# A change to a kernel

A Trainium2 kernel in raw Bass. Each change is traced through the code before it is run; then its result is given, and at the end why.

## The inputs

From the reference program:

~~~python
kernel_name = 'mk_perceiver_d2_seqx_r8_ce5e40'
~~~

The reference program's inputs, by name, type and shape:

~~~text
x: float32 [8, 64, 256]
ctx_2048: float32 [8, 128, 256]
L0_xattn_Wq: float32 [256, 256]
L0_xattn_bq: float32 [256]
L0_xattn_Wkv: float32 [256, 512]
L0_xattn_bkv: float32 [512]
L0_xattn_Wp: float32 [256, 256]
L0_xattn_bp: float32 [256]
L0_attn_Wq: float32 [256, 2048]
L0_attn_Wk: float32 [256, 2048]
L0_attn_Wv: float32 [256, 2048]
L0_attn_Wo: float32 [2048, 256]
L0_attn_lambda_init: float32 [16]
L0_ffn_w_gate: float32 [256, 8]
L0_ffn_w_gate_up: float32 [8, 256, 256]
L0_ffn_w_down: float32 [8, 128, 256]
L0_ffn_w_sh_gate_up: float32 [256, 1024]
L0_ffn_w_sh_down: float32 [512, 256]
L1_xattn_q_w: float32 [256, 2048]
L1_xattn_q_b: float32 [2048]
L1_xattn_k_w: float32 [256, 2048]
L1_xattn_k_b: float32 [2048]
L1_xattn_v_w: float32 [256, 2048]
L1_xattn_v_b: float32 [2048]
L1_xattn_ki_w: float32 [256, 2048]
L1_xattn_ki_b: float32 [2048]
L1_xattn_vi_w: float32 [256, 2048]
L1_xattn_vi_b: float32 [2048]
L1_xattn_o_w: float32 [2048, 256]
L1_xattn_o_b: float32 [256]
L1_xattn_nq_s: float32 [2048]
L1_xattn_nkt_s: float32 [2048]
L1_xattn_nki_s: float32 [2048]
L1_attn_W_latent: float32 [256, 128]
L1_attn_b_latent: float32 [128]
L1_attn_W_d: float32 [256, 2048]
L1_attn_b_d: float32 [2048]
L1_attn_W_proj: float32 [2048, 256]
L1_attn_b_proj: float32 [256]
L1_ffn_Wg: float32 [8, 256]
L1_ffn_w1: float32 [8, 704, 256]
L1_ffn_w3: float32 [8, 704, 256]
L1_ffn_w2: float32 [8, 256, 704]
~~~

## The kernel

This version passes the check below. Parts that the changes do not touch are left out, as marked.

~~~python
from contextlib import ExitStack
import numpy as np
import concourse.bass as bass
from concourse import mybir
ALU = mybir.AluOpType
ACT = mybir.ActivationFunctionType
AX = mybir.AxisListType
F32 = mybir.dt.float32
F32R = mybir.dt.float32r
BF16 = mybir.dt.bfloat16
I16 = mybir.dt.int16
P = 128
D = 256
C2 = D // P
B, T = 8, 64
NT = B * T // P
NTOK = B * T
S = 128
NKT = B
H = 16
HD0 = 16
HW = 64
HD = 128
E0, E1 = 8, 8
CH0 = 12
CH1 = 11
ROUND = 12582912.0
LN255 = float(np.log(255.0))
# ... lines 29 to 35 stand in the diff
L1A = (60, 8, 512, 512)
L1F = (68, 44, 512, 256)
QB, KB, VB, NQ, NK, DB = 0, 16, 32, 48, 64, 80
LB, XVB = 96, 97
NVEC = 99
R_BQ, R_BK, R_BP, R_OB, R_PB, R_LB, R_LAM = 0, D, 2 * D, 3 * D, 4 * D, 5 * D, 5 * D + HD
# ... lines 42 to 50 left out
def build(nc, x_in, ctx_in, w_x0, w_l0a, w_l0f, w_l1p, w_l1x, w_l1a, w_l1f, gates, vecs, rows, ident_in, mask_in, rope_in, rotm_in, wl_in, out):
    with ExitStack() as top:
        def sem(name):
            return top.enter_context(nc.semaphore(name))
        def sb(name, shape, dt=F32, ctx=top):
            return ctx.enter_context(nc.sbuf_tensor(name, shape, dt))
        ps = top.enter_context(nc.psum_tensor("ps", [P, 8, 512], F32))
# ... lines 58 to 70 left out
        vec = sb("vec", [P, NVEC])
# ... lines 72 to 78 left out
        raw = sb("raw", [P, 2, 1024])
# ... lines 80 to 83 left out
        ctx = sb("ctx", [P, NKT, D])
# ... lines 85 to 90 left out
        lam = sb("lam", [P, H])
# ... lines 92 to 98 left out
        wl = sb("wl", [P, C2, HD])
        wl_hi = sb("wl_hi", [P, C2, HD], F32R)
        wl_lo = sb("wl_lo", [P, C2, HD], F32R)
        loaded = [sem("ctx_loaded"), sem("ident_loaded"), sem("x_loaded"), sem("wkv_loaded"), sem("wqp_loaded"), sem("row_loaded")]
        set_up = sem("set_up")
        passed_pool, passed_pe = sem("passed_pool"), sem("passed_pe")
        ct_t, ct_hi_done, ct_lo_done, wx_split = sem("ct_t"), sem("ct_hi_done"), sem("ct_lo_done"), sem("wx_split")
        consts = sem("consts")
        a_loaded = [sem("a_loaded_0"), sem("a_loaded_1")]
        b_loaded = [sem("b_loaded_0"), sem("b_loaded_1")]
        a_hi, b_hi = sem("a_hi"), sem("b_hi")
        a_split, b_split = sem("a_split"), sem("b_split")
# ... lines 111 to 122 stand in the diff
        stored = sem("stored")
        def mm3(o, a, b, start, stop, **kw):
            nc.tensor.matmul(o, a[0], b[0], start=start, stop=False, **kw)
            nc.tensor.matmul(o, a[0], b[1], start=False, stop=False, **kw)
            return nc.tensor.matmul(o, a[1], b[0], start=False, stop=stop, **kw)
        def xt(c, lo, n):
            return xt_hi[:, c, lo:lo + n], xt_lo[:, c, lo:lo + n]
        def wa(u, lo, n):
            return wa_hi[:, u, lo:lo + n], wa_lo[:, u, lo:lo + n]
        def wb(u, lo, n, k0=0, k1=P):
            return wb_hi[k0:k1, u, lo:lo + n], wb_lo[k0:k1, u, lo:lo + n]
# ... lines 134 to 159 stand in the diff
            cols = slice(0, stage[2]) if part == "a" else slice(stage[2], stage[2] + stage[3])
            dst, loaded_, done, used = (wa_hi, a_loaded, a_hi, a_used) if part == "a" else (wb_hi, b_loaded, b_hi, b_used)
            act.wait_ge(loaded_[u], 16 * ((stride // 2) * i + k // 2) + 16)
            if old:
                act.wait_ge(used, n - 1)
            nc.scalar.activation(dst[:, u, 0:cols.stop - cols.start], raw[:, u, cols], ACT.Copy).then_inc(done, 1)
        def lo_part(pool, part, i, k, stage, stride=2):
            n, u = stride * i + k, k % 2
            cols = slice(0, stage[2]) if part == "a" else slice(stage[2], stage[2] + stage[3])
            hi, lo, ready, done = (wa_hi, wa_lo, a_hi, a_split) if part == "a" else (wb_hi, wb_lo, b_hi, b_split)
            w = cols.stop - cols.start
            pool.wait_ge(ready, n + 1)
            nc.gpsimd.tensor_tensor(lo[:, u, 0:w], raw[:, u, cols], hi[:, u, 0:w].bitcast(F32), ALU.subtract).then_inc(done, 1)
        def next_part(f, eng, i, u, stage, following, lead=1):
            n = 2 * i + u + lead if isinstance(i, int) else 0
            if n < stage[1] or (n == stage[1] and following):
                f(eng, "a", i, stage[0] + u + lead, following if n == stage[1] else stage)
# ... lines 177 to 184 left out
        def lo_parts(pool, stage, following, lead=1):
            def step(i, u):
                lo_part(pool, "b", i, stage[0] + u, stage)
                next_part(lo_part, pool, i, u, stage, following, lead)
            peeled(pool, stage[1], step)
# ... lines 190 to 213 left out
        def ln_dve_split(dve, n):
            for j in range(2):
                bank, hi, lo = ln_views(j)
# ... lines 217 to 221 left out
        def ln_pool(pool, n):
            for k in range(2):
                pool.wait_ge(ln_step, LNS * (2 * n + k + 1))
                cols = slice(2 * k, 2 * k + 2)
# ... lines 226 to 234 left out
        def ln_act(act, n):
            for j in range(2):
                bank, hi, _ = ln_views(j)
# ... lines 238 to 241 left out
        def y_start(off):
            src = twice(off) if off is not None else zero[:, :].broadcast_to([1, 512])
            for k in range(2):
                nc.tensor.matmul(ps[:, 6 + k, :], ones[0:1, :], src, start=True, stop=False, skip_group_check=True)
        def y_tile(t, o, w, first=False, final=False):
# ... lines 247 to 250 left out
        def y_add(o, w, first=False, final=False):
# ... lines 252 to 261 left out
        def flat(ap):
            return ap.rearrange("p a b -> p (a b)")
# ... lines 264 to 266 left out
        acc = sb("acc", [P, 1536], ctx=mc)
        m0 = ExitStack()
        wx = sb("wx", [P, C2, 1024], ctx=m0)
        wx_hi = sb("wx_hi", [P, C2, 1024], F32R, m0)
# ... lines 271 to 274 left out
        kres = sb("kres", [P, NKT, D], ctx=m0)
# ... lines 276 to 280 left out
        vr = sb("vr", [P, C2], ctx=m0)
        q_rep = sb("q_rep", [P, NT, (H + 2) * HW], BF16, m0)
        k_rep = sb("k_rep", [P, NKT, (H + 2) * HW], BF16, m0)
        vti = sb("vti", [P, C2, B * S], BF16, m0)
        vi = sb("vi", [P, NKT, D], BF16, m0)
        qt = sb("qt", [P, 2, NTOK], BF16, m0)
        kt = sb("kt", [P, 2, B * S], BF16, m0)
        ei = flat(kres[:]).bitcast(I16).rearrange("p (r n) -> p r n", r=RING)
        pt = flat(vf[:]).bitcast(BF16).rearrange("p (r n) -> p r n", r=RING)
        kb = sb("kb", [P, D], ctx=m0)
        nm = sb("nm", [P, 3], ctx=m0)
        nb = sb("nb", [P, 3], ctx=m0)
        sums = sb("sums", [P, 2, 8], ctx=m0)
        rs = sb("rs", [P, 8], ctx=m0)
        m0.close()
# ... lines 296 to 304 stand in the diff
        top8 = sb("top8", [P, NT, 8], ctx=m2)
        rep = sb("rep", [P, NT, 16], ctx=m2)
        sel = sb("sel", [P, NT, 8], ctx=m2)
        sh = sb("sh", [P, NT, 8], ctx=m2)
# ... lines 309 to 316 left out
        kst = sb("kst", [P, H, B * S], ctx=m3)
        qst = sb("qst", [P, H, NTOK], ctx=m3)
        nqk = sb("nqk", [P, H], ctx=m3)
        m3.close()
        sq = flat(soft[:])
        rq = flat(xn[:, 0:2, :])
        rk = flat(xn[:, 2:4, :]).rearrange("p (g k) -> p g k", g=4)
# ... lines 324 to 335 left out
        qn = sb("qn", [P, 2, NTOK], ctx=mu)
        kn = sb("kn", [P, 2, B * S], ctx=mu)
# ... lines 338 to 341 left out
        def setup_sync(sp):
            sp.dma_start(ctx[:], ctx_in).then_inc(loaded[0], 16)
            sp.dma_start(ident[:], ident_in).then_inc(loaded[1], 16)
            sp.dma_start(wx[:, :, D:3 * D], w_x0[:, :, D:3 * D]).then_inc(loaded[3], 16)
            sp.dma_start(row[:], rows).then_inc(loaded[5], 16)
            sp.dma_start(x[:], x_in).then_inc(loaded[2], 16)
# ... lines 348 to 352 left out
        def clear_idle(eng, buf, signal):
            heads = buf[:, :, 0:H * HW].rearrange("p t (h w) -> p t h w", w=HW)
            eng.memset(heads[:, :, :, 3 * HD0:HW], 0.0).then_inc(signal, 1)
            eng.memset(buf[:, :, H * HW:(H + 2) * HW], 0.0).then_inc(signal, 1)
# ... lines 357 to 365 left out
        def l0x_pe_before(pe):
# ... lines 367 to 374 left out
            nc.tensor.matmul(ps[:, 0, 0:D], ones[0:1, :], row[:, R_BK:R_BK + D], start=True, stop=True).then_inc(x0["kb"], 1)
            pe.wait_ge(x0["wk_lo"], 1)
            pe.wait_ge(ct_lo_done, 1)
            for j in range(2):
# ... lines 379 to 383 left out
                last.then_inc(x0["mm"], 1)
            pe.wait_ge(x0["kbe"], 1)
            ln_pe(pe, 0)
            def values(m):
                for j in range(2):
                    for c in range(C2):
                        cols = slice(2 * D + m * P, 2 * D + (m + 1) * P)
                        last = mm3(ps[:, VBANK[m][0] + j, :], (wx_hi[:, c, cols], wx_lo[:, c, cols]),
                                   (ct_hi[:, c, j * 512:(j + 1) * 512], ct_lo[:, c, j * 512:(j + 1) * 512]), c == 0, c == 1)
                last.then_inc(x0["mm"], 1)
            pe.wait_ge(wx_split, 1)
            values(0)
            pe.wait_ge(ln_lo, 2)
            pe.wait_ge(wx_split, 2)
            for k in range(2):
                nc.tensor.matmul(ps[:, k, :], ones[0:1, :], twice(R_BQ), start=True, stop=False, skip_group_check=True)
                for t in (2 * k, 2 * k + 1):
                    for c in range(C2):
                        last = mm3(ps[:, k, (t % 2) * D:(t % 2 + 1) * D], xt(c, t * P, P), (wx_hi[:, c, 0:D], wx_lo[:, c, 0:D]),
                                   False, t % 2 == 1 and c == 1, skip_group_check=True)
            last.then_inc(x0["mm"], 1)
            pe.wait_ge(x0["ke"], 1)
            values(1)
            pe.wait_ge(x0["qrep"], 1)
# ... lines 408 to 414 stand in the diff
            pe.wait_ge(x0["vti"], 1)
            for k in range(NKT):
                for c in range(C2):
                    last = nc.tensor.transpose(bank_bf(6 + k // 4)[:, (k % 4) * D + c * P:(k % 4) * D + (c + 1) * P], vti[:, c, k * P:(k + 1) * P], ident_bf[:])
            last.then_inc(x0["vi_t"], 1)
            pe.wait_ge(x0["vi"], 1)
        def l0x_turn(pe, pair, u):
            for t in range(NT):
                nc.tensor.transpose(bank_bf(0)[:, t * P:(t + 1) * P], q_rep[:, t, bass.ds(pair * 2 * HW, P)], ident_bf[:])
            for t in range(NKT):
                last = nc.tensor.transpose(bank_bf(1)[:, t * P:(t + 1) * P], k_rep[:, t, bass.ds(pair * 2 * HW, P)], ident_bf[:])
            last.then_inc(x0["turn"], 1)
        UNITS, VL, TURN, OUT = NT * H, 5, 2, 4
        def slot(m):
            return flat(ps[:, 2 + 2 * (m % 3):4 + 2 * (m % 3), :])
        def exists(i, n):
            return not isinstance(i, int) or n >= 0
        def l0x_pe_unit(pe, n):
# ... lines 433 to 445 left out
            if n >= VL:
# ... lines 447 to 453 left out
                last.then_inc(x0["pv"], 1)
            if k == TURN and pair + 1 < H // 2:
                l0x_turn(pe, pair + 1, 1 - u)
        def l0x_pe(pe):
# ... lines 458 to 468 left out
            nc.tensor.matmul(ps[:, 1, 0:H], ones[0:1, :], row[:, R_LAM:R_LAM + H], start=True, stop=True).then_inc(l0["lam"], 1)
            y_start(R_BP)
            pe.wait_ge(x0["at_lo"], 2)
            for t in range(NT):
                for c in range(C2):
                    last = y_tile(t, xt(c, t * P, P), (wx_hi[:, c, 3 * D:], wx_lo[:, c, 3 * D:]), False, c == 1)
            last.then_inc(x0["y"], 1)
        def l0x_pool(pool):
            for k, n in ((2, 1), (0, 2), (3, 3)):
                pool.wait_ge(x0["wx_hi"], n)
                cols = slice(k * D, (k + 1) * D)
                nc.gpsimd.tensor_tensor(wx_lo[:, :, cols], wx[:, :, cols], wx_hi[:, :, cols].bitcast(F32), ALU.subtract).then_inc(wx_split, 1)
            qv = qf[:].rearrange("p t (h e) -> p (t h) e", e=HD0)
            pool.wait_ge(x0["q1"], 1)
            nc.gpsimd.tensor_tensor(qv, qv, qr[:].unsqueeze(2).broadcast_to([P, NT * H, HD0]), ALU.mult).then_inc(x0["q2"], 1)
            pool.wait_ge(x0["vr"], 1)
            nc.gpsimd.tensor_tensor(flat(vti[:]), flat(vf[:]), rnd[:, :].broadcast_to([P, C2 * B * S]), ALU.subtract).then_inc(x0["vti"], 1)
        def l0x_pool_units(pool):
            def unit(n):
                r = n % RING
                pool.wait_ge(turned_in[r], (n // RING + 1) * 16)
                if n >= RING:
                    pool.wait_ge(x0["pv"], n - RING + 1)
                nc.gpsimd.tensor_copy(pt[:, r, :], pti[:, r, :]).then_inc(x0["pt"], 1)
# ... lines 493 to 498 stand in the diff
                sp.wait_ge(x0["e"], n + 1)
                if n >= RING:
                    sp.wait_ge(x0["pt"], n - RING + 1)
                sp.dma_start_transpose(pti[:, r, :].rearrange("p (k q) -> p k q", q=P), ei[:, r, :]).then_inc(turned_in[r], 16)
        def l0x_act(act):
            act.wait_ge(loaded[3], 16)
            nc.scalar.activation(wx_hi[:, :, D:3 * D], wx[:, :, D:3 * D], ACT.Copy).then_inc(x0["wx_hi"], 1)
            act.wait_ge(ct_t, 1)
            for c in range(C2):
                last = nc.scalar.activation(ct_hi[:, c, :], flat(ps[:, 2 + 2 * c:4 + 2 * c, :]), ACT.Copy)
            last.then_inc(ct_hi_done, 1)
            act.wait_ge(x0["kb"], 1)
            nc.scalar.activation(kb[:], ps[:, 0, 0:D], ACT.Copy).then_inc(x0["kbe"], 1)
            act.wait_ge(loaded[4], 32)
            for k in (0, 3):
                nc.scalar.activation(wx_hi[:, :, k * D:(k + 1) * D], wx[:, :, k * D:(k + 1) * D], ACT.Copy).then_inc(x0["wx_hi"], 1)
            ln_act(act, 0)
            def values(c):
                act.wait_ge(x0["mm"], (3, 5)[c])
                nc.scalar.activation(vf[:, c, :], flat(ps[:, VBANK[c][0]:VBANK[c][1], :]), ACT.Identity, bias=vec[:, XVB + c:XVB + c + 1]).then_inc(x0["ve"], 1)
            def key_part(r, j, src):
                dst = k_rep[:, 4 * j:4 * j + 4, 0:H * HW].rearrange("p t (h w) -> p t h w", w=HW)[:, :, :, r * HD0:(r + 1) * HD0]
                nc.scalar.activation(dst, src[:, 4 * j:4 * j + 4, :].rearrange("p t (h e) -> p t h e", e=HD0), ACT.Copy).then_inc(x0["k1"] if r == 0 else x0["k2"], 1)
            act.wait_ge(consts, CONSTS)
            values(0)
            act.wait_ge(x0["mm"], 4)
            nc.scalar.activation(flat(qf[:]), flat(ps[:, 0:2, :]), ACT.Copy, scale=0.25).then_inc(x0["qe"], 1)
            for j in range(2):
                act.wait_ge(x0["kd"], j + 1)
                key_part(0, j, kf)
            values(1)
            for j in range(2):
                act.wait_ge(x0["kres"], j + 1)
                key_part(1, j, kres)
            def turned(pair, u):
                act.wait_ge(x0["turn"], pair + 1)
                nc.scalar.activation(qt[:, u, :], bank_bf(0)[:, 0:NTOK], ACT.Copy).then_inc(x0["qt"], 1)
# ... lines 536 to 543 left out
                nc.scalar.activation(ei[:, n % RING, :], slot(n), ACT.Exp, bias=nb[:, n % 3:n % 3 + 1],
                                     scale=qs[:, col:col + 1], accum_out=sums[:, u, k:k + 1]).then_inc(x0["e"], 1)
                if k == TURN and pair + 1 < H // 2:
                    turned(pair + 1, 1 - u)
# ... lines 548 to 553 stand in the diff
            act.wait_ge(l0["lam"], 1)
            nc.scalar.activation(lam[:], ps[:, 1, 0:H], ACT.Exp, scale=-1.0).then_inc(l0["lam"], 1)
# ... lines 556 to 562 stand in the diff
            nc.vector.tensor_tensor(wx_lo[:, :, D:2 * D], wx[:, :, D:2 * D], wx_hi[:, :, D:2 * D].bitcast(F32), ALU.subtract).then_inc(x0["wk_lo"], 1)
            dve.wait_ge(ct_hi_done, 1)
            for k in range(C2):
                last = nc.vector.tensor_tensor(ct_lo[:, k, :], flat(ps[:, 2 + 2 * k:4 + 2 * k, :]), ct_hi[:, k, :].bitcast(F32), ALU.subtract)
# ... lines 567 to 572 left out
            def amax(src, s):
                nc.vector.tensor_reduce(s, src, AX.X, ALU.max, apply_absolute_value=True).then_inc(step, 1)
                c.up()
            def scale_of(s, r, sem_done):
                dve.wait_ge(step, c.base + c.n)
                nc.vector.tensor_scalar(s, s, 1.0 / 127.0, 1e-8, ALU.mult, ALU.max).then_inc(step, 1)
# ... lines 579 to 582 left out
            def heads(ap, j):
# ... lines 584 to 586 left out
            for j in range(2):
                dve.wait_ge(x0["mm"], j + 1)
                dve.wait_ge(x0["kbe"], 1)
                nc.vector.tensor_tensor(kf[:, 4 * j:4 * j + 4, :], ps[:, 2 + 2 * j:4 + 2 * j, :].rearrange("p b (t d) -> p (b t) d", d=D),
                                        kb[:].unsqueeze(1).broadcast_to([P, 4, D]), ALU.add).then_inc(x0["ke"], 1)
                if j == 0:
                    ln_dve_split(dve, 0)
                dve.wait_ge(x0["ke"], j + 1)
                amax(heads(kf, j), ks[:, 4 * H * j:4 * H * (j + 1)])
            scale_of(ks[:], kr[:], step)
            for j in range(2):
                nc.vector.tensor_tensor(heads(kf, j), heads(kf, j), per_head(kr, j), ALU.mult).then_inc(step, 1)
                c.up()
            for j in range(2):
                dve.wait_ge(step, c.n - 1 + j)
                kj = kf[:, 4 * j:4 * j + 4, :].rearrange("p t d -> p (t d)")
                nc.vector.tensor_scalar(kj, kj, ROUND, ROUND, ALU.add, ALU.subtract).then_inc(x0["kint"], 1)
            for j in range(2):
                dve.wait_ge(x0["kint"], j + 1)
                nc.vector.tensor_tensor(heads(kf, j), heads(kf, j), per_head(ks, j), ALU.mult).then_inc(x0["kd"], 1)
# ... lines 607 to 617 left out
                nc.vector.tensor_tensor(by_tile(kres, j), by_tile(kf, j), key_part(0, j), ALU.subtract).then_inc(x0["kres"], 1)
# ... lines 619 to 627 left out
                nc.vector.tensor_tensor(key_part(2, j), by_tile(kres, j), key_part(1, j), ALU.subtract).then_inc(x0["krep"], 1)
# ... lines 629 to 637 left out
            def outputs(pair, u):
                dve.wait_ge(x0["pv"], 8 * pair + 8)
# ... lines 640 to 645 left out
            def unit(n):
                k, pair, u = n % 8, n // 8, (n // 8) % 2
                if n < UNITS:
# ... lines 649 to 654 left out
                    nc.vector.tensor_scalar(nb[:, n % 3:n % 3 + 1], nm[:, n % 3:n % 3 + 1], qs[:, col:col + 1], LN255, ALU.mult, ALU.add).then_inc(x0["nb"], 1)
# ... lines 656 to 660 left out
            for n in range(UNITS + OUT + 1):
                unit(n)
                if n == VI_TURN:
                    dve.wait_ge(x0["vi_t"], 1)
                    nc.vector.tensor_copy(vi[:].rearrange("p k d -> p (k d)"), flat(ps[:, 6:8, :]).bitcast(BF16)).then_inc(x0["vi"], 1)
            for k in range(C2):
                dve.wait_ge(x0["at_hi"], k + 1)
                nc.vector.scalar_tensor_tensor(xt_lo[:, k, :], ps[:, 2 + k, :], vs[:, k:k + 1], xt_hi[:, k, :].bitcast(F32), ALU.mult, ALU.subtract).then_inc(x0["at_lo"], 1)
            lc = Count(0)
            dve.wait_ge(l0["lam"], 2)
            nc.vector.tensor_scalar(lam[:], lam[:], 1.0, None, ALU.add).then_inc(l0["dve"], 1)
            dve.wait_ge(l0["dve"], lc.up())
            nc.vector.reciprocal(lam[:], lam[:]).then_inc(l0["dve"], 1)
            dve.wait_ge(l0["dve"], lc.up())
            nc.vector.tensor_scalar(lam[:], lam[:], -1.0, None, ALU.mult).then_inc(l0["dve"], 1)
            dve.wait_ge(l0["dve"], lc.up())
            close_y(dve, 0, (x0["y"], 1))
        N1 = L0A[0]
        def by_batch(ap):
# ... lines 680 to 702 stand in the diff
                last = nc.tensor.transpose(ps[:, 3, g * P:(g + 1) * P], dd[:, u, g * P:(g + 1) * P], ident[:])
# ... lines 704 to 716 stand in the diff
            pe.wait_ge(l0["ke"], h + 1)
            apart(pe)
            for b in range(B):
                p, g = place(b)
                for f in range(2):
                    r = slice(T * f, T * f + T)
                    last = nc.tensor.matmul(ps[T * p:T * (p + 1), f, g * T:(g + 1) * T], qh[r, b * T:(b + 1) * T], kh[r, b * T:(b + 1) * T], start=True, stop=True)
            last.then_inc(l0["s"], 1)
        def l0a_out(pe, h, u, first=False, final=False):
# ... lines 726 to 762 stand in the diff
                act.wait_ge(l0["t"], h + 1)
# ... lines 764 to 799 stand in the diff
        def groups(ap, n=8):
            return ap.rearrange("p (g k) -> p g k", g=n)
        def wide(ap, n, k):
            return ap.unsqueeze(2).broadcast_to([P, n, k])
        def l0a_dve(dve):
            ln_dve(dve, 1)
            dve.wait_ge(la["whi"], 1)
            nc.vector.tensor_tensor(flat(wl_lo[:]), flat(wl[:]), flat(wl_hi[:]).bitcast(F32), ALU.subtract).then_inc(la["wlo"], 1)
            dve.wait_ge(ff["ghi"], 1)
            nc.vector.tensor_tensor(gate_lo[:].rearrange("p a b e -> p (a b e)"), gate[:].rearrange("p a b e -> p (a b e)"),
                                    gate_hi[:].rearrange("p a b e -> p (a b e)").bitcast(F32), ALU.subtract).then_inc(ff["glo"], 1)
# ... lines 811 to 822 stand in the diff
                dve.wait_ge(l0["se"], h + 1)
                nc.vector.tensor_reduce(mx[:], groups(st), AX.X, ALU.max).then_inc(l0["dve"], 1)
                dve.wait_ge(l0["dve"], c.up())
                nc.vector.tensor_tensor(groups(st), groups(st), wide(mx[:], 8, T), ALU.subtract).then_inc(l0["sh"], 1)
                dve.wait_ge(l0["e"], h + 1)
                nc.vector.tensor_reduce(sm[:], groups(pr[:, u, :]), AX.X, ALU.add).then_inc(l0["dve"], 1)
                dve.wait_ge(l0["dve"], c.up())
                nc.vector.reciprocal(rc[:], sm[:]).then_inc(l0["dve"], 1)
                dve.wait_ge(l0["dve"], c.up())
                nc.vector.tensor_scalar(rc[:, 4:8], rc[:, 4:8], lam[:, bass.ds(h, 1)], None, ALU.mult).then_inc(l0["dve"], 1)
                dve.wait_ge(l0["dve"], c.up())
                nc.vector.tensor_tensor(groups(pr[:, u, :]), groups(pr[:, u, :]), wide(rc[:], 8, T), ALU.mult).then_inc(l0["dve"], 1)
# ... lines 835 to 847 stand in the diff
        def route_pe(pe, k):
            for t in range(NT):
                for c in range(C2):
                    last = mm3(ps[:, 6, 8 * t:8 * t + 8], xt(c, t * P, P), (gate_hi[:, k, c, :], gate_lo[:, k, c, :]), c == 0, c == 1)
# ... lines 852 to 854 left out
        def route_act(act, k):
            act.wait_ge(ff["shift"], k + 1)
            nc.scalar.activation(sh[:], sh[:], ACT.Tanh).then_inc(ff["e"], 1)
        def route_dve(dve, k):
# ... lines 859 to 870 left out
            nc.vector.scalar_tensor_tensor(sh[:], wide(ssum[:], NT, 8), -0.5, lg[:, :, 0:8], ALU.mult, ALU.add).then_inc(ff["shift"], 1)
# ... lines 872 to 881 left out
            nc.vector.tensor_scalar(sh[:], sh[:], 1.0, 0.5, ALU.add, ALU.mult).then_inc(ff["comb"], 1)
            dve.wait_ge(ff["comb"], 2 * k + 1)
            nc.vector.tensor_tensor(comb[:, 0:8, :].rearrange("p e t -> p t e"), sel[:], sh[:], ALU.mult).then_inc(ff["comb"], 1)
        def ffn_up(pe, n, m, u):
            pe.wait_ge(a_split, n + 1)
# ... lines 887 to 892 left out
        def ffn_down(m, u, bank, r0, r1, first, final, closing=False):
# ... lines 894 to 1020 left out
            nc.vector.tensor_tensor(acc[:, 0:1024], acc[:, 0:1024], sq[:, 0:1024], ALU.add).then_inc(l1["acck"], 1)
# ... lines 1022 to 1029 left out
            nc.vector.tensor_scalar(kst[:, bass.ds(m, 1), :].rearrange("p a n -> p (a n)"), flat(ps[:, 2 * u:2 * u + 2, :]), vec[:, bass.ds(m + KB, 1)], None, ALU.add).then_inc(l1["kst"], 1)
# ... lines 1031 to 1071 left out
        def l1x_pe(pe):
# ... lines 1073 to 1081 left out
            pe.wait_ge(l1["accq"], H)
            pe.wait_ge(l1["acck"], H)
            pe.wait_ge(l1["qst"], H)
            for t in range(NKT + NT):
                last = nc.tensor.matmul(ps[:, 2, t:t + 1], acc[:, t * P:(t + 1) * P], ones[:, 0:1], start=True, stop=True)
            last.then_inc(l1["ms"], 1)
            pe.wait_ge(l1["diag"], 1)
            for k in range(3):
                nc.tensor.matmul(ps[:, 2 + k, :], ones[:, :], acc[:, k * 512:(k + 1) * 512], start=True, stop=True).then_inc(l1["ms"], 1)
            pe.wait_ge(l1["rk"], 1)
            pe.wait_ge(l1["placed"], 1)
# ... lines 1093 to 1105 left out
            with pe.Fori(2, H // 2) as i:
# ... lines 1107 to 1114 left out
            elif m is H + 2 and 6 > 4:
                f(eng, "a", i, NX + u - 2, L1A)
            if within(m - 3) and exists(m, m - 4):
                f(eng, "b", i, NX + u - 3, L1X)
# ... lines 1119 to 1126 stand in the diff
                    lo_part(pool, part, i, NP + u + 1, L1P)
# ... lines 1128 to 1134 stand in the diff
                for u in range(2):
                    proj(i, u)
            pool.wait_ge(l1["var"], 1)
            nc.gpsimd.tensor_tensor(rms[:], rms[:], neghalf[:, 0:1].broadcast_to([P, NKT + NT]), ALU.pow).then_inc(l1["var"], 1)
            pool.wait_ge(l1["rk"], 1)
            def head(m, u):
                if exists(m, m - 2):
                    pool.wait_ge(l1["s"], m - 1)
                nc.gpsimd.tensor_tensor(qn[:, u, :], qst[:, bass.ds(m, 1), :].rearrange("p a n -> p (a n)"), rq, ALU.mult).then_inc(l1["qn"], 1)
            def turn(i, u):
                m = 2 * i + u
                if within(m):
                    head(m, u)
                split_x(lo_part, pool, i, u)
# ... lines 1149 to 1151 left out
            with pool.Fori(2, H // 2) as i:
# ... lines 1153 to 1156 left out
        def l1x_act(act):
# ... lines 1158 to 1166 left out
            act.wait_ge(l1["ms"], 4)
            nc.scalar.activation(rq, ps[:, 4, :], ACT.Copy).then_inc(l1["rk"], 1)
            def exps(m, u):
                act.wait_ge(l1["sh"], m + 1)
                if exists(m, m - 2):
                    act.wait_ge(l1["t"], m - 1)
                nc.scalar.activation(pr[:, u, :], st, ACT.Exp, scale=HD ** -0.5).then_inc(l1["e"], 1)
            def turned(h):
                act.wait_ge(l1["t"], h + 1)
                nc.scalar.activation(flat(ptx[:]), ps[:, 2, :], ACT.Copy).then_inc(l1["te"], 1)
            def mixed(h):
                act.wait_ge(l1["u"], h + 1)
                if exists(h, h - 1):
                    act.wait_ge(a_used, h + NX)
                nc.scalar.activation(flat(u_hi[:]), flat(ps[:, 3:5, :]), ACT.Copy).then_inc(l1["uhi"], 1)
            def outs(h, u):
                act.wait_ge(a_used, h + NX + 1)
                if exists(h, h - 2):
                    act.wait_ge(b_used, h + NX - 1)
                nc.scalar.activation(ot_hi[:, u, 0, :], ps[:, 5, :], ACT.Identity, bias=vec[:, bass.ds(h + VB, 1)]).then_inc(l1["ohi"], 1)
            def keys(m, u):
                if exists(m, m - 2):
                    act.wait_ge(l1["s"], m - 1)
                nc.scalar.activation(kn[:, u, :], kst[:, bass.ds(m, 1), :].rearrange("p a n -> p (a n)"), ACT.Copy).then_inc(l1["kn"], 1)
            def turn(i, k):
# ... lines 1192 to 1196 left out
                split_x(hi_part, act, i, k)
# ... lines 1198 to 1207 left out
            with act.Fori(2, H // 2 - 1) as i:
                for u in range(2):
                    turn(i, u)
            for u in range(5):
                turn(H // 2 - 1, u)
# ... lines 1213 to 1220 stand in the diff
                for u in range(2):
                    proj_dve(dve, 2 * i + u, u)
            proj_acc(dve, H - 1)
            dve.wait_ge(l1["ms"], 1)
            nc.vector.tensor_scalar(rms[:], ps[:, 2, 0:NKT + NT], 1.0 / (H * HD), 1e-6, ALU.mult, ALU.add).then_inc(l1["var"], 1)
            dve.wait_ge(l1["var"], 2)
            nc.vector.tensor_tensor(acc[:].rearrange("p (t n) -> p t n", n=P), ident[:].unsqueeze(1).broadcast_to([P, NKT + NT, P]),
                                    rms[:].unsqueeze(2).broadcast_to([P, NKT + NT, P]), ALU.mult).then_inc(l1["diag"], 1)
            dve.wait_ge(l1["ms"], 3)
            for p in range(2):
                r = slice(T * p, T * (p + 1))
                last = nc.vector.tensor_copy(rk[r].rearrange("p (G e) k -> p G e k", e=2), ps[r, 2:4, :].rearrange("p G (q e k) -> p q G e k", q=2, e=2)[:, p])
            last.then_inc(l1["placed"], 1)
            dve.wait_ge(l1["placed"], 1)
            def scores(m, u):
                c = Count(STEPS1 * m)
                dve.wait_ge(l1["s"], m + 1)
                nc.vector.tensor_tensor(st, ps[:, u, :], rk.rearrange("p g k -> p (g k)"), ALU.mult).then_inc(l1["se"], 1)
                dve.wait_ge(l1["se"], m + 1)
                nc.vector.tensor_reduce(mx[:, 0:4], groups(st, 4), AX.X, ALU.max).then_inc(l1["dve"], 1)
                dve.wait_ge(l1["dve"], c.up())
                nc.vector.tensor_tensor(groups(st, 4), groups(st, 4), wide(mx[:, 0:4], 4, S), ALU.subtract).then_inc(l1["sh"], 1)
            def weights(m, u):
# ... lines 1244 to 1249 left out
                nc.vector.tensor_tensor(groups(pr[:, u, :], 4), groups(pr[:, u, :], 4), wide(rc[:, 0:4], 4, S), ALU.mult).then_inc(l1["p"], 1)
            def mixed(h):
                dve.wait_ge(l1["uhi"], h + 1)
                nc.vector.tensor_tensor(flat(u_lo[:]), flat(ps[:, 3:5, :]), flat(u_hi[:]).bitcast(F32), ALU.subtract).then_inc(l1["ulo"], 1)
            def outs(h, u):
                dve.wait_ge(l1["ohi"], h + 1)
                nc.vector.scalar_tensor_tensor(ot_lo[:, u, 0, :], ps[:, 5, :], vec[:, bass.ds(h + VB, 1)], ot_hi[:, u, 0, :].bitcast(F32), ALU.add, ALU.subtract).then_inc(l1["olo"], 1)
# ... lines 1257 to 1282 left out
        def l1a_scores(pe, j):
# ... lines 1284 to 1287 left out
            for b in range(B):
                cols = slice(b * T, (b + 1) * T)
# ... lines 1290 to 1299 left out
        def l1a_pv(pe, j, u):
# ... lines 1301 to 1304 left out
            for b in range(B):
                k0 = T * (b % 2)
# ... lines 1307 to 1433 left out
                nc.vector.tensor_tensor(groups(st), groups(ps[:, 3, :]), mask[:].unsqueeze(1).broadcast_to([P, 8, T]), ALU.add).then_inc(la["se"], 1)
# ... lines 1435 to 1437 left out
                nc.vector.tensor_tensor(groups(st), groups(st), wide(mx[:], 8, T), ALU.subtract).then_inc(la["sh"], 1)
# ... lines 1439 to 1487 left out
        def l1f_act(act):
# ... lines 1489 to 1491 left out
            for k in range(CHUNKS):
# ... lines 1493 to 1495 left out
                if k + 2 < CHUNKS:
                    hi_part(act, "a", 0, NF + k + 2, L1F)
# ... lines 1498 to 1510 left out
            ffn_add(dve, 6, E1 - 1, NF + CHUNKS, E1 - 1 + CH0)
        block = top.enter_context(nc.Block())
        @block.sync
# ... lines 1514 to 1523 stand in the diff
        @block.gpsimd
        def _(pool):
            setup_pool(pool)
# ... lines 1527 to 1558 left out
def kernel(**inputs):
# ... lines 1560 to 1574 left out
    w_l0a = cat([by_head(g["L0_attn_Wq"], HD), by_head(g["L0_attn_Wk"], HD), by_head(g["L0_attn_Wv"], HD), head_rows(g["L0_attn_Wo"], H)], axis=2)
# ... lines 1576 to 1588 left out
    cols = [g[k].reshape(H, P).T for k in ("L1_xattn_q_b", "L1_xattn_ki_b", "L1_xattn_vi_b", "L1_xattn_nq_s", "L1_xattn_nki_s", "L1_attn_b_d")]
# ... lines 1590 to 1616 left out
~~~

## The check

Each version is built for the chip and then run in the instruction-level simulator with its race detector on. The run must end, and the outputs must be finite and agree with the reference within bounds. A version can fail by a data race, a semaphore race, a deadlock, NaN or inf, wrong values, a read of memory that it has not written, or a refusal by the build. The simulator fills memory that was never written with NaN and refuses most reads of bytes that still belong to an earlier tile.

## Change 1, to the kernel above

~~~diff
--- before.py
+++ after.py
@@ -29,7 +29,8 @@
 RING = 4
 SENT = -3.0e38
 WA, WB = 768, 512
-L0A = (0, 16, 768, 256)
+L0A = (0, 16, 512, 256)
+VG = 4
 L0F = (16, 12, 512, 256)
 L1P = (28, 16, 256, 256)
 L1X = (44, 16, 256, 256)
@@ -111,12 +112,13 @@
         a_used, b_used = sem("a_used"), sem("b_used")
         ln_step, ln_pow, ln_xn, ln_t, ln_hi, ln_lo = (sem(n) for n in ("ln_step", "ln_pow", "ln_xn", "ln_t", "ln_hi", "ln_lo"))
         x0 = {n: sem("x0_" + n) for n in (
-            "wx_hi", "kz", "kb", "kbe", "wk_lo", "mm", "qe", "ke", "ve", "dve", "q1", "q2", "vr", "qrep", "kint", "kd", "k1", "kres", "k2", "krep", "idbf", "vti", "vi_t", "vi",
+            "wx_hi", "kb", "kbe", "wk_lo", "mm", "qe", "ke", "ve", "dve", "q1", "q2", "vr", "qrep", "kint", "kd", "k1", "kres", "k2", "krep", "idbf", "vti", "vi_t", "vi",
             "turn", "qt", "kt", "s", "nm", "nb", "e", "pt", "pv", "rs", "out", "y", "at_t", "at_hi", "at_lo")}
         turned_in = [sem("x0_turned_in_%d" % r) for r in range(RING)]
-        l0 = {n: sem("l0_" + n) for n in ("lam", "q", "k", "qe", "ke", "ve", "s", "se", "dve", "sh", "e", "d", "t", "te", "pv", "ohi", "olo")}
+        wv_loaded, wv_hi, wv_lo = sem("wv_loaded"), sem("wv_hi"), sem("wv_lo")
+        l0 = {n: sem("l0_" + n) for n in ("lam", "q", "v", "qe", "ke", "ve", "s", "se", "dve", "sh", "e", "d", "t", "te", "pv", "ohi", "olo")}
         ff = {n: sem("ff_" + n) for n in ("lg", "dve", "shift", "e", "comb", "ghi", "glo", "g", "sg", "h", "hhi", "hlo", "ev")}
-        l1 = {n: sem("l1_" + n) for n in ("acc0", "nqk", "sqq", "kst", "qst", "sqk", "acck", "accq", "ms", "var", "rk", "diag", "placed", "qn", "kn", "s", "se", "dve", "sh", "e", "p", "t", "te", "u", "uhi", "ulo", "ohi", "olo")}
+        l1 = {n: sem("l1_" + n) for n in ("set", "sqq", "kst", "qst", "sqk", "acck", "accq", "ms", "var", "rk", "diag", "placed", "qn", "kn", "s", "se", "dve", "sh", "e", "p", "t", "te", "u", "uhi", "ulo", "ohi", "olo")}
         la = {n: sem("la_" + n) for n in ("whi", "wlo", "lt", "lte", "late", "rot", "dve", "kr", "krot", "q", "qe", "s", "se", "sh", "e", "p", "t", "te", "pv", "ohi", "olo")}
         x_ready = sem("x_ready")
         y_done = sem("y_done")
@@ -134,26 +136,38 @@
         SET_UP = 6
         def apart(eng):
             eng.sem_inc(passed_pool if eng is nc.gpsimd else passed_pe, 1)
-        def load_block(sp, n, k, m, src, stage):
+        def load_block(sp, n, k, m, src, stage, skip=0, first=False):
             u, a, cols = k % 2, stage[2], stage[2] + stage[3]
             old = not isinstance(n, int) or n >= 2
             if old:
                 sp.wait_ge(a_split, n - 1)
-                if isinstance(n, int):
+                if first:
                     sp.wait_ge(b_split, n - 1)
             block_of = src[bass.ds(m, 1)].rearrange("a p m -> p (a m)")
             sp.dma_start(raw[:, u, 0:a], block_of[:, 0:a]).then_inc(a_loaded[u], 16)
             if old:
                 sp.wait_ge(b_split, n - 1)
-            sp.dma_start(raw[:, u, a:cols], block_of[:, a:cols]).then_inc(b_loaded[u], 16)
-        def load_first(sp, src, stage):
+            sp.dma_start(raw[:, u, a:cols], block_of[:, a + skip:cols + skip]).then_inc(b_loaded[u], 16)
+        def load_first(sp, src, stage, skip=0):
             for u in range(2):
-                load_block(sp, stage[0] + u, u, u, src, stage)
+                load_block(sp, stage[0] + u, u, u, src, stage, skip, True)
         def load_rest(sp, src, stage):
             first, count = stage[0], stage[1]
             with sp.Fori(1, count // 2) as i:
                 for u in range(2):
                     load_block(sp, 2 * i + (first + u), u, 2 * i + u, src, stage)
+        def load_values(sp, g):
+            if g:
+                sp.wait_ge(wv_lo, g)
+            heads = w_l0a[VG * g:VG * (g + 1), :, 4 * P:6 * P].rearrange("a p (c d) -> c p a d", c=C2)
+            for c in range(C2):
+                sp.dma_start(wv_raw[:, c, :].rearrange("p (a d) -> p a d", a=VG), heads[c]).then_inc(wv_loaded, 16)
+        def load_heads(sp):
+            load_values(sp, 1)
+            for n in range(2, H):
+                if n % VG == 0 and n // VG + 1 < H // VG:
+                    load_values(sp, n // VG + 1)
+                load_block(sp, n, n % 2, n, w_l0a, L0A, 2 * P)
         def hi_part(act, part, i, k, stage, stride=2):
             n, u = stride * i + k, k % 2
             old = not isinstance(n, int) or n >= 2
@@ -296,9 +310,12 @@
         m1 = ExitStack()
         qh = sb("qh", [P, 512], ctx=m1)
         kh = sb("kh", [P, 512], ctx=m1)
-        vh = sb("vh", [P, 2, NT, HD], ctx=m1)
         dd = sb("dd", [P, 2, 256], ctx=m1)
         ddt = sb("ddt", [P, 2, P], ctx=m1)
+        vh = sb("vh", [P, 2, NT, VG, HD], ctx=m1)
+        sb("spare", [P, 256], ctx=m1)
+        wv_raw = sb("wv_raw", [P, C2, VG * HD], ctx=m1)
+        wv = sb("wv", [P, 2, 2, C2, VG * HD], F32R, m1)
         m1.close()
         m2 = ExitStack()
         lg = sb("lg", [P, NT, 16], ctx=m2)
@@ -408,7 +425,7 @@
             pe.wait_ge(x0["krep"], 2)
             pe.wait_ge(x0["qe"], 1)
             pe.wait_ge(x0["ve"], 2)
-            pe.wait_ge(x0["idbf"], 1)
+            pe.wait_ge(x0["idbf"], 3)
             l0x_turn(pe, 0, 0)
         VI_TURN = 1
         def l0x_turn_values(pe):
@@ -493,6 +510,8 @@
             pool.wait_ge(x0["vti"], 1)
             for n in range(UNITS):
                 unit(n)
+            lo_part(pool, "a", 0, L0A[0], L0A)
+            value_lo(pool, 0)
         def l0x_sync(sp):
             for n in range(UNITS):
                 r = n % RING
@@ -548,6 +567,8 @@
             turned(0, 0)
             for n in range(UNITS):
                 unit(n)
+            hi_part(act, "a", 0, L0A[0], L0A)
+            value_hi(act, 0)
             for c in range(C2):
                 act.wait_ge(x0["at_t"], c + 1)
                 nc.scalar.activation(xt_hi[:, c, :], ps[:, 2 + c, :], ACT.Copy, scale=vs[:, c:c + 1]).then_inc(x0["at_hi"], 1)
@@ -556,7 +577,7 @@
         def l0x_dve(dve):
             c = Count(0)
             step = x0["dve"]
-            clear_idle(nc.vector, k_rep, x0["kz"])
+            clear_idle(nc.vector, k_rep, x0["idbf"])
             dve.wait_ge(loaded[1], 16)
             nc.vector.tensor_copy(ident_bf[:], ident[:]).then_inc(x0["idbf"], 1)
             dve.wait_ge(x0["wx_hi"], 1)
@@ -680,23 +701,27 @@
             return ap.rearrange("p (b e k) -> p e b k", e=2, k=T)
         def banks45():
             return ps[:, 4:6, 0:256].rearrange("p e (b k) -> p e b k", k=T)
+        def wv_of(g, c):
+            return wv[:, g % 2, 0, c, :], wv[:, g % 2, 1, c, :]
+        def l0a_values(pe, g, t, bank):
+            n = VG * g + t
+            pe.wait_ge(wv_lo, g + 1)
+            if n >= VG:
+                pe.wait_ge(l0["ve"], n)
+            for c in range(C2):
+                last = mm3(ps[:, bank, :], xt(c, t * P, P), wv_of(g, c), c == 0, c == 1)
+            last.then_inc(l0["v"], 1)
         def l0a_project(pe, h, u):
-            n = h + N1
-            pe.wait_ge(a_split, n + 1)
+            pe.wait_ge(a_split, h + N1 + 1)
             for k, name in enumerate(("q", "k")):
-                if exists(h, h - 1):
+                if h >= 1:
                     pe.wait_ge(l0["se"], h)
                 for c in range(C2):
                     last = mm3(ps[:, k, :], wa(u, 2 * P * k + c * P, P), (xt_hi[:, c, :], xt_lo[:, c, :]), c == 0, c == 1)
-                last.then_inc(l0[name], 1)
-            if exists(h, h - 1):
-                pe.wait_ge(l0["ve"], h)
-            for t in range(NT):
-                for c in range(C2):
-                    last = mm3(ps[:, 2, t * P:(t + 1) * P], xt(c, t * P, P), wa(u, 4 * P + c * P, P), c == 0, c == 1)
-            last.then_inc(a_used, 1)
+                last.then_inc(l0[name] if k == 0 else a_used, 1)
         def l0a_turn(pe, h, u):
             pe.wait_ge(l0["d"], h + 1)
+            pe.wait_ge(l0["ve"], NT)
             if exists(h, h - 1):
                 pe.wait_ge(l0["te"], h)
             for g in range(2):
@@ -704,13 +729,14 @@
             last.then_inc(l0["t"], 1)
         def l0a_pv(pe, h, u):
             pe.wait_ge(l0["te"], h + 1)
+            pe.wait_ge(l0["ve"], VG * (h // VG + 1))
             if exists(h, h - 1):
                 pe.wait_ge(l0["olo"], h)
             apart(pe)
             for b in range(B):
                 p, g = place(b)
                 k0 = T * (b % 2)
-                last = nc.tensor.matmul(ps[:, 4 + b % 2, (b // 2) * T:(b // 2 + 1) * T], vh[k0:k0 + T, u, b // 2, :], ddt[k0:k0 + T, g // 2, T * p:T * (p + 1)], start=True, stop=True)
+                last = nc.tensor.matmul(ps[:, 4 + b % 2, (b // 2) * T:(b // 2 + 1) * T], vh[k0:k0 + T, h // VG % 2, b // 2, h % VG, :], ddt[k0:k0 + T, g // 2, T * p:T * (p + 1)], start=True, stop=True)
             last.then_inc(l0["pv"], 1)
         def l0a_scores(pe, h, u):
             pe.wait_ge(l0["qe"], h + 1)
@@ -726,37 +752,55 @@
             pe.wait_ge(l0["olo"], h + 1)
             pe.wait_ge(b_split, h + N1 + 1)
             y_add(lambda t: (ot_hi[:, u, 0, t * P:(t + 1) * P], ot_lo[:, u, 0, t * P:(t + 1) * P]), wb(u, 0, D), first, final).then_inc(b_used, 1)
-        def l0a_pe_head(pe, h, u):
+        def l0a_pe_head(pe, h):
+            u = h % 2
             l0a_project(pe, h, u)
-            if exists(h, h - 1):
+            if h == 0:
+                for t in range(NT):
+                    l0a_values(pe, 0, t, 2 + t)
+            if h >= 1:
                 l0a_turn(pe, h - 1, 1 - u)
             l0a_scores(pe, h, u)
-            if exists(h, h - 2):
-                l0a_out(pe, h - 2, u, isinstance(h, int) and h == 2)
-            if exists(h, h - 1):
+            if h >= 2:
+                l0a_out(pe, h - 2, u, h == 2)
+            if h >= 1:
                 l0a_pv(pe, h - 1, 1 - u)
+            if h + VG < H:
+                l0a_values(pe, h // VG + 1, h % VG, 2)
         def l0a_pe(pe):
             ln_pe(pe, 1)
             pe.wait_ge(x_ready, 2)
             pe.wait_ge(l0["lam"], 2)
             pe.wait_ge(ln_lo, 4)
-            for h in range(4):
-                l0a_pe_head(pe, h, h % 2)
-            with pe.Fori(2, H // 2) as i:
-                for u in range(2):
-                    l0a_pe_head(pe, 2 * i + u, u)
+            for h in range(H):
+                l0a_pe_head(pe, h)
             l0a_turn(pe, H - 1, 1)
             l0a_out(pe, H - 2, 0)
             l0a_pv(pe, H - 1, 1)
             l0a_out(pe, H - 1, 1, final=True)
+        def value_lo(pool, g):
+            pool.wait_ge(wv_hi, g + 1)
+            nc.gpsimd.tensor_tensor(flat(wv[:, g % 2, 1]), flat(wv_raw[:]), flat(wv[:, g % 2, 0]).bitcast(F32), ALU.subtract).then_inc(wv_lo, 1)
         def l0a_pool(pool):
-            lo_part(pool, "a", 0, L0A[0], L0A)
             ln_pool(pool, 1)
             lo_part(pool, "a", 0, L0A[0] + 1, L0A)
-            lo_parts(pool, L0A, L0F, 2)
+            value_lo(pool, 1)
+            for h in range(H):
+                lo_part(pool, "b", 0, N1 + h, L0A)
+                if h + 2 < H:
+                    lo_part(pool, "a", 0, N1 + h + 2, L0A)
+                if h % VG == 3 and h // VG + 2 < H // VG:
+                    value_lo(pool, h // VG + 2)
+            lo_part(pool, "a", 0, N1 + H, L0F)
+        def value_hi(act, g):
+            act.wait_ge(wv_loaded, 32 * (g + 1))
+            if g >= 2:
+                act.wait_ge(l0["v"], VG * (g - 1))
+            nc.scalar.activation(flat(wv[:, g % 2, 0]), flat(wv_raw[:]), ACT.Copy).then_inc(wv_hi, 1)
         def l0a_act(act):
-            hi_part(act, "a", 0, L0A[0], L0A)
             ln_act(act, 1)
+            hi_part(act, "a", 0, N1 + 1, L0A)
+            value_hi(act, 1)
             nc.scalar.activation(flat(wl_hi[:]), flat(wl[:]), ACT.Copy).then_inc(la["whi"], 1)
             nc.scalar.activation(gate_hi[:].rearrange("p a b e -> p (a b e)"), gate[:].rearrange("p a b e -> p (a b e)"), ACT.Copy).then_inc(ff["ghi"], 1)
             def turned(h):
@@ -764,36 +808,31 @@
                 nc.scalar.activation(flat(ddt[:]), ps[:, 3, 0:2 * P], ACT.Copy).then_inc(l0["te"], 1)
             def after(h, u):
                 act.wait_ge(l0["pv"], h + 1)
-                if exists(h, h - 2):
+                if h >= 2:
                     act.wait_ge(b_used, h + N1 - 1)
                 nc.scalar.activation(by_batch(ot_hi[:, u, 0, :]), banks45(), ACT.Copy).then_inc(l0["ohi"], 1)
-            def head(i, u):
-                h = 2 * i + u
+            for h in range(H):
+                u = h % 2
                 act.wait_ge(l0["q"], h + 1)
-                if exists(h, h - 1):
+                if h >= 1:
                     act.wait_ge(l0["s"], h)
                 nc.scalar.activation(qh[:], ps[:, 0, :], ACT.Copy).then_inc(l0["qe"], 1)
-                act.wait_ge(l0["k"], h + 1)
+                act.wait_ge(a_used, N1 + h + 1)
                 nc.scalar.activation(kh[:], ps[:, 1, :], ACT.Copy).then_inc(l0["ke"], 1)
-                if exists(h, h - 1):
-                    hi_part(act, "b", i, N1 + u - 1, L0A)
-                next_part(hi_part, act, i, u, L0A, None)
-                if exists(h, h - 1):
+                if h >= 1:
+                    hi_part(act, "b", 0, N1 + h - 1, L0A)
+                if h + 2 < H:
+                    hi_part(act, "a", 0, N1 + h + 2, L0A)
+                if h % VG == 3 and h // VG + 2 < H // VG:
+                    value_hi(act, h // VG + 2)
+                if h >= 1:
                     turned(h - 1)
                 act.wait_ge(l0["sh"], h + 1)
                 nc.scalar.activation(pr[:, u, :], st, ACT.Exp, scale=T ** -0.5).then_inc(l0["e"], 1)
-                if exists(h, h - 1):
+                if h >= 1:
                     after(h - 1, 1 - u)
-            for u in range(2):
-                head(0, u)
-            with act.Fori(1, H // 2 - 1) as i:
-                for u in range(2):
-                    head(i, u)
-            for u in range(2):
-                head(H // 2 - 1, u)
-            if 6 > 1:
-                hi_part(act, "a", 0, N1 + H, L0F)
             hi_part(act, "b", 0, N1 + H - 1, L0A)
+            hi_part(act, "a", 0, N1 + H, L0F)
             turned(H - 1)
             after(H - 1, 1)
         STEPS0 = 5
@@ -811,12 +850,16 @@
             def after(h, u):
                 dve.wait_ge(l0["ohi"], h + 1)
                 nc.vector.tensor_tensor(by_batch(ot_lo[:, u, 0, :]), banks45(), by_batch(ot_hi[:, u, 0, :]).bitcast(F32), ALU.subtract).then_inc(l0["olo"], 1)
+            def values(g, t, bank):
+                dve.wait_ge(l0["v"], VG * g + t + 1)
+                if g >= 2:
+                    dve.wait_ge(l0["pv"], VG * (g - 1))
+                nc.vector.tensor_copy(vh[:, g % 2, t, :, :].rearrange("p a d -> p (a d)"), ps[:, bank, :]).then_inc(l0["ve"], 1)
             def head(h, u):
                 c = Count(3 + STEPS0 * h)
-                dve.wait_ge(a_used, h + N1 + 1)
-                if exists(h, h - 2):
-                    dve.wait_ge(l0["pv"], h - 1)
-                nc.vector.tensor_copy(vh[:, u, :, :].rearrange("p t d -> p (t d)"), ps[:, 2, :]).then_inc(l0["ve"], 1)
+                if h == 0:
+                    for t in range(NT):
+                        values(0, t, 2 + t)
                 dve.wait_ge(l0["s"], h + 1)
                 nc.vector.tensor_tensor(st.rearrange("p (f g k) -> p f g k", f=2, g=4), ps[:, 0:2, 0:256].rearrange("p f (g k) -> p f g k", g=4),
                                         mask[:].unsqueeze(1).unsqueeze(1).broadcast_to([P, 2, 4, T]), ALU.add).then_inc(l0["se"], 1)
@@ -835,13 +878,12 @@
                 dve.wait_ge(l0["dve"], c.up())
                 assert c.n == STEPS0
                 nc.vector.tensor_tensor(dd[:, u, :], pr[:, u, 0:256], pr[:, u, 256:512], ALU.add).then_inc(l0["d"], 1)
-                if exists(h, h - 1):
+                if h >= 1:
                     after(h - 1, 1 - u)
-            for u in range(2):
-                head(u, u)
-            with dve.Fori(1, H // 2) as i:
-                for u in range(2):
-                    head(2 * i + u, u)
+                if h + VG < H:
+                    values(h // VG + 1, h % VG, 2)
+            for h in range(H):
+                head(h, h % 2)
             after(H - 1, 1)
             close_y(dve, 1, (b_used, N1 + H))
         RSTEPS = 6
@@ -1119,8 +1161,8 @@
         def l1x_pool(pool):
             ln_pool(pool, 3)
             lo_part(pool, "b", 0, NP, L1P)
-            nc.gpsimd.memset(acc[:], 0.0).then_inc(l1["acc0"], 1)
-            nc.gpsimd.tensor_tensor(nqk[:], vec[:, NQ:NQ + H], vec[:, NK:NK + H], ALU.mult).then_inc(l1["nqk"], 1)
+            nc.gpsimd.memset(acc[:], 0.0).then_inc(l1["set"], 1)
+            nc.gpsimd.tensor_tensor(nqk[:], vec[:, NQ:NQ + H], vec[:, NK:NK + H], ALU.mult).then_inc(l1["set"], 1)
             def proj(i, u):
                 m = 2 * i + u
                 for part in "ab":
@@ -1128,7 +1170,7 @@
                 pool.wait_ge(l1["sqq"], m + 1)
                 nc.gpsimd.tensor_tensor(acc[:, 1024:1536], acc[:, 1024:1536], sq[:, 1024:1536], ALU.add).then_inc(l1["accq"], 1)
                 pool.wait_ge(l1["accq"], m + 1)
-            pool.wait_ge(l1["acc0"], 1)
+            pool.wait_ge(l1["set"], 1)
             for u in range(2):
                 proj(0, u)
             with pool.Fori(1, H // 2) as i:
@@ -1213,8 +1255,7 @@
         STEPS1 = 3
         def l1x_dve(dve):
             ln_dve(dve, 3)
-            dve.wait_ge(l1["acc0"], 1)
-            dve.wait_ge(l1["nqk"], 1)
+            dve.wait_ge(l1["set"], 2)
             for u in range(2):
                 proj_dve(dve, u, u)
             with dve.Fori(1, H // 2) as i:
@@ -1514,10 +1555,16 @@
         def _(sp):
             setup_sync(sp)
             for src, stage in zip((w_l0a, w_l0f, w_l1p, w_l1x, w_l1a, w_l1f)[:6], (L0A, L0F, L1P, L1X, L1A, L1F)):
-                load_first(sp, src, stage)
                 if stage is L0A:
+                    load_first(sp, src, stage, 2 * P)
+                    sp.wait_ge(x0["qrep"], 1)
+                    sp.wait_ge(x0["krep"], 2)
+                    load_values(sp, 0)
                     l0x_sync(sp)
-                load_rest(sp, src, stage)
+                    load_heads(sp)
+                else:
+                    load_first(sp, src, stage)
+                    load_rest(sp, src, stage)
             sp.wait_ge(ff["ev"], CH0 - 1 + E1)
             sp.dma_start(out, x[:]).then_inc(stored, 16)
             sp.wait_ge(stored, 16)
~~~

### Trace

1. Hunks in order.
- L0A goes from 768 to 512 "a" columns; `VG = 4` is new.
- Semaphores: `kz`, `l0["k"]`, `acc0`, `nqk` go; `l0["v"]`, `wv_loaded`, `wv_hi`, `wv_lo`, `l1["set"]` come.
- `load_block` gains `skip` and `first`; `load_values` and `load_heads` are new.
- m1: `vh` grows and moves; `spare`, `wv_raw`, `wv` are new.
- PE waits `idbf` for 3; `clear_idle` on `k_rep` signals `idbf`.
- Block 0 and value group 0 are split at the end of l0x by ScalarE and GpSimd.
- L0 attention is unrolled; values go four heads at a time through bank 2 (group 0 through banks 2..5).
- L1 uses `set`; the sync program is reordered.

2. Columns. `w_l0a` holds Wq, Wk, Wv, Wo, 256 each. "a" loads 0:512. "b" loads `block_of[:, a + skip:cols + skip]` = 768:1024, which is Wo. `load_values` takes `4 * P:6 * P` = 512:768, split as (c d), matching the removed `wa(u, 4 * P + c * P, P)`. Destination column a*128+d of `wv_raw[:, c]` agrees with `vh[..., h % VG, :]` after `"p a d -> p (a d)"`. One value matmul is 128x128 by 128x512 fp32 output, exactly one bank. The values are right.

3. m1 offsets from its base: qh 0, kh 2048, dd 4096, ddt 6144, vh 7168 to 23552, spare to 24576, wv_raw 24576 to 28672, wv 28672 to 45056. m0 begins with wx and wx_hi (0 to 16384); lines 271 to 274 are left out. Does `wv_raw` hit live data while l0x runs? `spare` rounds it to 24576, which is three 8 KiB buffers, and 4096 bytes is the size of qf. sync waits `x0["qrep"]` 1 and `x0["krep"]` 2 before `load_values(sp, 0)`, fitting a dead qf. Group 0 of wv then spans 8 KiB, the size of kf, and group 1 the size of vf (the home of `pt`). The printed lines do not confirm that order, and do not contradict it.

4. If that is the order: ScalarE writes wv group 0 after its last unit. It read kf itself in `key_part(0, j, kf)` and waited `x0["kres"]` 2, which follows VectorE's printed read of kf. Group 1 (over pt) is written after `ln_act(1)`, behind the attention output that needs the last `pv`. vh lies over wx, wx_hi and wx_lo; its first write waits `l0["v"]`, raised by a PE matmul issued after the `y_tile` matmuls. The tensor engine page says matmuls complete in program order, so those reads are over.

5. Do two DMAs on `wv_loaded` let a wait through early? `load_values(g)` waits `wv_lo >= g`, so group g-1 has landed and been read by GpSimd, and by ScalarE through `wv_hi`. The wait is 32*(g+1), the full count of everything issued. Closed.

6. Slot reuse in wv. `value_hi(2)` waits `v >= 4`, all readers of group 0; `value_hi(3)` waits `v >= 8`. The lo half follows through `wv_hi`. vh slot: `values(2, t)` waits `pv >= 4`, `values(3, t)` waits `pv >= 8`: heads 0..3 and 4..7 finished. `l0a_pv` for head h waits `ve >= VG * (h // VG + 1)`: heads 0..3 need 4, head 4 needs 8, head 15 needs 16. VectorE's `ve` totals 4 + 12 = 16. Good.

7. Banks. At h=0 the values fill 2..5. The transpose to bank 3 waits `l0["ve"], NT`; pv in 4 and 5 waits `ve >= 4`. Bank 2 for n=4 waits `ve >= 4`, for n=5 `ve >= 5`, so VectorE has read it. Earlier readers of banks 2..5 in l0x: PE waited `at_lo` 2, which follows VectorE's units and, through `at_hi`, ScalarE's. No collision appears.

8. Deadlock, start. sync issues blocks 0 and 1, then group 0, then the unit transposes, then `load_values(1)` on `wv_lo >= 1`, raised by GpSimd after its units. ScalarE's `value_hi(0)` needs only group 0's load. Block 2's "a" needs `a_split` 1, given by the early `lo_part`. Its "b" needs `b_split` 1: GpSimd h=0, from ScalarE's `hi_part b 0` at h=1, which needs q 2, so `a_split` 2: GpSimd's `lo_part a 1`, before its loop. `value_lo(1)` also precedes the loop. ScalarE h=0 needs block 2's "a", already issued. No cycle.

9. Middle trip, h=3 and 4. ScalarE h=3: `hi b 2` needs `b_used` 1 (PE out(0) at h=2). `hi a 5` needs sync's n=5, past block 4's "b", which needs `b_split` 3; that comes from the `hi b 2` just done. `value_hi(2)` needs 96, and sync loaded group 2 ahead of block 4. GpSimd h=3 needs `hi b 3` from ScalarE h=4, which needs `q` 5 from `l0a_project(4)`; PE issues that before it waits `wv_lo` 3 in `l0a_values(2, 0)`. Closed. Group 3 (sync n=8, ScalarE and GpSimd h=7, PE h=8) repeats this.

10. Last trip. Blocks 16 and 17 wait `b_split` 15 and 16. ScalarE does `hi b 15` then `hi a 16`; GpSimd does `lo b 15` then `lo a 16`: the same order. `hi a 16` needs `a_used` 15, already 16. The removed lead-2 tail also ended at 16, so L0F finds the same state.

11. Dropping the early `b_split` wait for integer n: within L0A "a" fills raw 0:512 and "b" 512:768, disjoint. Across stages `first` is True and both are awaited. `l0["k"]` is replaced by `a_used`, raised by the last k matmul; ScalarE's `a_used >= h + 1` covers that bank.

12. `idbf`: two memsets and one copy, all VectorE, total 3, awaited whole. `set`: two GpSimd increments. Can GpSimd's `set >= 1` be met by the second? Each Q7 core takes instructions in order, and the GPSIMD page counts an instruction complete only when all eight cores are done, so the second cannot complete before the memset. VectorE waits 2. A leftover use of `kz` would sit in unprinted lines; none is printed.

13. Semaphores printed: 155 before, 156 after, under the 256 the Trainium skill gives; reserved ones are not shown. m1 at 45056 bytes sits well inside the extent m0 already needs. `spare` is only padding.

14. Weighing: no printed wait is short and no cycle was found. The riskiest new access is the early DMA into `wv_raw` and the split into wv while l0x finishes, closed by the `qrep`, `krep` and `kres` waits if the unprinted order is wx_lo, qf, kf, vf, as the exact sizes suggest. The forecast is a pass.

Verdict before the run: it passes the check (chance of passing: 80 in 100).

### Result

The version passed the check.

## Why change 1 passed

A near version deadlocked:

~~~text
DeadlockException: Deadlock detected!
simulate(): machine quiescent with 29 timeline(s) still parked — deadlock:
  core 0 I-1531: parked on SemWait { wait: SyncWait { sync_type: semaphore, id: 114, ant_name: Some("a_loaded_0"), wait_mode: sem_ge_imm, wait_value: Some(32), wait_reg: None }, receive_overhead_ns: 4 }
  core 0 I-266: parked on SemWait { wait: SyncWait { sync_type: semaphore, id: 121, ant_name: Some("b_split"), wait_mode: sem_ge_imm, wait_value: Some(1), wait_reg: None }, receive_overhead_ns: 0 }
[cut]
~~~

From that version to this one:

~~~diff
--- before.py
+++ after.py
@@ -137,10 +137,10 @@
         def apart(eng):
             eng.sem_inc(passed_pool if eng is nc.gpsimd else passed_pe, 1)
-        def load_block(sp, n, k, m, src, stage, skip=0):
+        def load_block(sp, n, k, m, src, stage, skip=0, first=False):
             u, a, cols = k % 2, stage[2], stage[2] + stage[3]
             old = not isinstance(n, int) or n >= 2
             if old:
                 sp.wait_ge(a_split, n - 1)
-                if isinstance(n, int):
+                if first:
                     sp.wait_ge(b_split, n - 1)
             block_of = src[bass.ds(m, 1)].rearrange("a p m -> p (a m)")
@@ -151,5 +151,5 @@
         def load_first(sp, src, stage, skip=0):
             for u in range(2):
-                load_block(sp, stage[0] + u, u, u, src, stage, skip)
+                load_block(sp, stage[0] + u, u, u, src, stage, skip, True)
         def load_rest(sp, src, stage):
             first, count = stage[0], stage[1]
@@ -164,6 +164,7 @@
                 sp.dma_start(wv_raw[:, c, :].rearrange("p (a d) -> p a d", a=VG), heads[c]).then_inc(wv_loaded, 16)
         def load_heads(sp):
+            load_values(sp, 1)
             for n in range(2, H):
-                if n % VG == 2 and n // VG + 1 < H // VG:
+                if n % VG == 0 and n // VG + 1 < H // VG:
                     load_values(sp, n // VG + 1)
                 load_block(sp, n, n % 2, n, w_l0a, L0A, 2 * P)
@@ -789,5 +790,5 @@
                 if h + 2 < H:
                     lo_part(pool, "a", 0, N1 + h + 2, L0A)
-                if h % VG == 1 and h // VG + 2 < H // VG:
+                if h % VG == 3 and h // VG + 2 < H // VG:
                     value_lo(pool, h // VG + 2)
             lo_part(pool, "a", 0, N1 + H, L0F)
@@ -823,5 +824,5 @@
                 if h + 2 < H:
                     hi_part(act, "a", 0, N1 + h + 2, L0A)
-                if h % VG == 1 and h // VG + 2 < H // VG:
+                if h % VG == 3 and h // VG + 2 < H // VG:
                     value_hi(act, h // VG + 2)
                 if h >= 1:
~~~

The easiest break is the load order at the start of the L0 heads. ScalarE at h=0 runs `hi_part(act, "a", 0, N1 + h + 2, L0A)`, waiting for block 2's "a": `a_loaded_0` at 32. It copies block 0's "b" only at h=1; GpSimd then raises `b_split` to 1.

In the near version `if isinstance(n, int):` held for the unrolled block 2, so sync waited `b_split` 1 before loading that "a". That closes a cycle. The message shows both ends: I-1531 on `a_loaded_0` 32 (likely ScalarE; no engine is named) and I-266 on `b_split` 1 (likely sync). With `if first:`, and only `load_first` passing True, block 2's "a" waits for `a_split` 1 alone. The rule comes from the code's queue order, confirmed by the message.

A second cycle stood behind it (not run). The near version split group 2 at h=1, while sync loaded it before block 6, behind block 3's "b", which waits `b_split` 2; ScalarE supplies that at h=2. Now group 2 loads at n=4 and is split at h=3, and `load_values(sp, 1)` stands ahead of the loop. Block 3's "b" needs only `hi_part` "b" 1 from h=2, so ScalarE reaches h=3 and the load is already issued.

The trace in hindsight. The forecast was right. Step 8 decided it: "ScalarE h=0 needs block 2's "a", already issued" is the link the near version broke; step 9 closes the later cycle for groups 2 and 3. Steps 3, 4 and 14 guess the left-out buffer order; the pass fits that guess without printing it. Step 13 recounts to 155 and 156, but leaves reserved semaphores open: `a_loaded_0`, the 15th created, has id 114, and `b_split`, the 22nd, id 121, so ids likely start at 100 and the 156th is 255, with no room left. Step 14 names the early DMA as riskiest, though the near run shows the load order was the tight spot.

To carry over. When a hardware loop is unrolled in Python, check every `isinstance(n, int)` branch that now becomes true, and trace each added wait through the in-order engine that must satisfy it.
